# A change to a kernel

A Trainium2 kernel in raw Bass. Each change is traced through the code before it is run; then its result is given, and at the end why.

## The inputs

From the reference program:

~~~python
kernel_name = 'mk_pixart_seq_d1_seqx_r4_8f379d'
~~~

The reference program's inputs, by name, type and shape:

~~~text
x: float32 [8, 512, 256]
cond_1024: float32 [8, 256]
ctx_1024: float32 [8, 64, 256]
L0_xcond_ln_gamma: float32 [256]
L0_xcond_ln_beta: float32 [256]
L0_xcond_Wq: float32 [256, 256]
L0_xcond_Wk: float32 [256, 256]
L0_xcond_Wv: float32 [256, 256]
L0_xcond_router_W: float32 [768, 3]
L0_xcond_router_b: float32 [3]
L0_xcond_e_w1: float32 [3, 768, 512]
L0_xcond_e_b1: float32 [3, 512]
L0_xcond_e_w2: float32 [3, 512, 256]
L0_xcond_e_b2: float32 [3, 256]
L0_xcond_gate_w1: float32 [768, 256]
L0_xcond_gate_b1: float32 [256]
L0_xcond_gate_w2: float32 [256, 256]
L0_xcond_gate_b2: float32 [256]
L0_xcond_out_w: float32 [256, 256]
L0_xcond_out_b: float32 [256]
~~~

## The kernel

This version passes the check below. Parts that the changes do not touch are left out, as marked.

~~~python
from contextlib import ExitStack
import concourse.bass as bass
from concourse import mybir
F32 = mybir.dt.float32
F32R = mybir.dt.float32r
ALU = mybir.AluOpType
ACT = mybir.ActivationFunctionType
AX_X = mybir.AxisListType.X
PART = 128
LN_EPS = 1e-05
SPLIT_PASSES = ((0, 0), (0, 1), (1, 0))
HI, LO = 0, 1
def build(nc, x, cond, ctx, ln_gamma, ln_beta, Wq, Wk, Wv, router_W, router_b,
          e_w1, e_b1, e_w2, e_b2, gate_w1, gate_b1, gate_w2, gate_b2, out_w, out_b, out):
    B, T, H = x.shape
    NP = ctx.shape[1]
    E, _, R = e_w1.shape
    KC = H // PART
    NT = T // PART
    GB = H // PART
    EB = R // PART
    NB = GB + E * EB
    NCOL = NB * PART
    RP = 4
    TURN0 = 1
    NPAIR = B // 2
    STACK0 = 3
    assert 2 * NP == PART and B * NP == 512 and T == 512 and KC == 2
    FIRST = [0] + [GB + EB * e for e in range(E)]
    COUNT = [GB] + [EB] * E
    COLS = [slice(f * PART, (f + n) * PART) for f, n in zip(FIRST, COUNT)]
    NG = 1 + E
    GROUP_OF = [g for g in range(NG) for _ in range(COUNT[g])]
    FIRST_NORM = (2, 3)
    NORM_SLOTS = ((8, 13), (7, 9)) + (B - 2) * ((4, 9),)
    SUM_SLOTS = ((), (10, 12)) + (B - 2) * ((10, 12),)
    QUADS = 4
    QROWS = PART // QUADS
    assert QUADS * KC * QROWS == H
    LAG = 2
    SLOTS = B * NB
    EARLY = 2
    es = ExitStack()
    with es:
        def sb(name, shape, dt=F32):
            return es.enter_context(nc.sbuf_tensor(name, shape, dt))
        def sem(name):
            return es.enter_context(nc.semaphore(name))
        NJ = T // QROWS
        HRING = 3
        SC = NP + 2 * RP
        VGAP = 16
        VCOL = VGAP + NCOL
        ROUTER = slice(GB * PART, GB * PART + RP)
        VCOLS = [slice(0, ROUTER.stop)] + [slice(VGAP + c.start, VGAP + c.stop) for c in COLS[1:]]
        VDST = [COLS[0]] + VCOLS[1:]
        NROWS = NB + 4 * KC + E * KC + B * KC
        ident = sb("ident", [PART, PART])
        ones8 = sb("ones8", [8, PART])
        zb = sb("zb", [PART, NB, B])
        cols = sb("cols", [PART, NROWS])
        part_red = sb("part_red", [NP, 2, NJ])
        whole_red = sb("whole_red", [NP, 2, NJ])
        w1n = sb("w1n", [PART, 2, KC, NCOL], F32R)
        w2 = sb("w2", [PART, 2, E * EB, H], F32R)
        gw2 = sb("gw2", [PART, 2, GB, H], F32R)
        vw = sb("vw", [PART, 2, NCOL], F32R)
        nx = sb("nx", [PART, 2, 2, KC, T], F32R)
        h = sb("h", [PART, HRING, 2, T], F32R)
        wT = sb("wT", [PART, 2, T], F32R)
        hf = sb("hf", [PART, 2, T])
        nxf = sb("nxf", [PART, KC, T])
        xn = sb("xn", [PART, NT, H])
        xq = sb("xq", [PART, NJ, H // QUADS])
        quad = sb("quad", [PART, NJ, H // QUADS])
        soft = sb("soft", [NP, T])
        wfull = sb("wfull", [NP, T])
        p_bc12 = sb("p_bc12", [PART, E - 1, T])
        qk_pair = sb("qk_pair", [PART, KC, B - STACK0, 2, NP], F32R)
        qkr = sb("qkr", [PART, 2, KC, STACK0, SC], F32R)
        vr = sb("vr", [PART, SC], F32R)
        ve = sb("ve", [PART, NT])
        vw_pair = sb("vw_pair", [PART, 2, VCOL], F32R)
        xhat0 = quad[:, :, :].rearrange("p j c -> p (j c)").rearrange("p (t h) -> p t h", t=NT)
        quad_blocks = quad[:, :, :].rearrange("p j (k a) -> p k j a", k=KC)
        xq_blocks = xq[:, :, :].rearrange("p j (k a) -> p k j a", k=KC)
        warm = h[:, HRING - 1, LO, 0:2 * PART]
        nxf_blocks = nxf[:, :, :].rearrange("p k (j b) -> p k j b", b=QROWS)
        soft_blocks = soft[:, :].rearrange("p (j a) -> p j a", a=QROWS)
        logit_blocks = soft_blocks[0:QROWS, :, :]
        b2o = sb("b2o", [PART, KC, E])
        gb2_half = sb("gb2_half", [PART, KC])
        silu_of_one = sb("silu_of_one", [8, 1])
        rows = hf[0:NROWS, 0, 0:PART]
        RK = 3 * KC
        router_rows = hf[0:RK, 0, PART:PART + E * PART]
        gw2_raw = hf[:, 1, :].rearrange("p (k n) -> p k n", k=GB)
        C_B1, C_GAMMA, C_BETA = 0, NB, NB + KC
        C_B2 = C_BETA + KC
        C_COND = C_B2 + E * KC
        C_GB2 = C_COND + B * KC
        C_OUTB = C_GB2 + KC
        wr = sb("wr", [PART, 3 * KC, RP])
        rb_bc = sb("rb_bc", [8, E])
        lb = sb("lb", [8, RP])
        lb_diag = sb("lb_diag", [8, B, RP])
        lb_bc = sb("lb_bc", [PART, B, RP])
        stats = sb("stats", [PART, NT, 6])
        mv = sb("mv", [PART, NT, 2])
        rstd = sb("rstd", [PART, NT])
        minus_half = sb("minus_half", [PART, NT])
        red3 = sb("red3", [QROWS, 4, NJ])
        upper_red = red3[:, 0:2, :]
        lg = sb("lg", [QROWS, NJ, RP])
        lge = sb("lge", [QROWS, NJ, E])
        ph_pair = sb("ph_pair", [2 * QROWS, RP * NJ])
        ph, phT = ph_pair[0:QROWS, :], ph_pair[QROWS:2 * QROWS, :]
        ph_et = ph[:, 0:E * NJ].rearrange("p (e j) -> p j e", j=NJ)
        red_nx = sb("red_nx", [PART, E, NT])
        rg = sb("rg", [PART, KC, E - 1])
        CT = 32
        cond_cols = sb("cond_cols", [PART, KC, CT])
        betas = cond_cols[:, :, B:2 * B]
        z_rows = sb("z_rows", [PART, PART])
        lg_nx = sb("lg_nx", [QROWS, NJ, E])
        prod = nxf[:, :, :].rearrange("p k n -> p (k n)").rearrange("p (t i c) -> p t i c", t=NT, i=KC)
        xn_parts = xn[:, :, :].rearrange("p t (i c) -> p t i c", i=KC)
        rdiff_dram = nc.dram_tensor("rdiff_dram", [E - 1, H], F32, kind="Internal").ap()
        xhat_dram = nc.dram_tensor("xhat_dram", [T, H], F32, kind="Internal").ap()
        prob_dram = nc.dram_tensor("prob_dram", [RP, T], F32, kind="Internal").ap()
        WORK = 5120 + 8
        gap = sb("gap", [PART, 8])
        raw = ExitStack()
        w1v = raw.enter_context(nc.sbuf_tensor("w1v", [PART, KC, VCOL], F32))
        vT = raw.enter_context(nc.sbuf_tensor("vT", [PART, KC, B * NP], F32))
        STAGES = 3
        stage = raw.enter_context(nc.sbuf_tensor("stage", [PART, STAGES, KC, 512], F32))
        work = raw.enter_context(nc.sbuf_tensor("work", [PART, WORK], F32))
# ... lines 139 to 159 left out
        HI_STAGE = (None, 2, 0, 1)
        stage_hi = sb("stage_hi", [PART, STAGES, KC, 512], F32R)
        kept = sb("kept", [PART, 3584])
        VGATE = VCOLS[0].stop
        HIGHS = KC * VGATE + KC * (B * NP - PART)
# ... lines 165 to 168 left out
        VREST = KC * (B * NP - PART)
# ... lines 170 to 172 left out
        VSPLITS = ("w1v1", "w1v3", "w1v2", "w1v0", "vT")
        VSPLIT = {n: i + 1 for i, n in enumerate(VSPLITS)}
        bank = [es.enter_context(nc.psum_tensor(f"bank{i}", [PART, 512], F32)) for i in range(8)]
        GT_BANK = (4, 6)
        PAIR_BANK = (7, 7, 7, 7)
        FIRST_PAIR_BANK = (4, 3, 7, 7)
        B2_BANK = 6
        ZBIAS_BANK = (2, 5, 7, 7)
        ZB, AB, MB = (0, 1, 2), (3, 4, 5), (6, 7)
        LAST_BANKS = (AB[2], MB[1], AB[0], AB[1])
# ... lines 183 to 217 left out
        s_h = sem("s_h")
        s_hlo = sem("s_hlo")
        s_w2f = sem("s_w2f")
        s_w2 = sem("s_w2")
# ... lines 222 to 232 left out
        def stage_of(kind, g):
            u = staged.index((kind, g))
            transfers = sum(1 if k == "c" else QUADS for k, _ in staged[u % STAGES:u + 1:STAGES])
            return u % STAGES, (s_stage[u % STAGES], 16 * transfers)
        FIRST_PLAN = {0: ["b2o","ewT0"], 1: ["zt1"], 2: ["b2+","rm_+"], 3: ["owhi","fold0","owlo","ewt1","shi2"], 4: ["zb2","zc2","px_","ehi1","slo2+","elo1+","pr_"], 5: ["zt2","za2"], 6: ["rb","ewt2","fold1","split3","ehi2","elo2+"], 7: ["xt","vwp3"], 8: ["fold2","nx","vsplit1"], 9: ["zb3","zc3","sc+","vsplit3"], 10: ["zt3","za3","vsplit2"], 11: ["ex+", "wg"], 12: ["whi+"], 13: ["wlo+"]}
        SECOND_PLAN = {0: ["lg_+"], 1: ["px_+"], 2: ["pr_", "vsplit0"], 3: ["vsplit4"], 4: ["nx"], 6: ["vwp0", "sc+"], 7: ["vwp1+"], 8: ["ex", "wg"], 9: ["vwp2+"], 10: ["wlo"], 11: ["whi", "vwp3"], 12: ["lg+"], 13: ["pr"]}
        THIRD_PLAN = {0: ["px_"], 2: ["nx"], 3: ["rs"], 5: ["sc"], 7: ["wg"], 8: ["ex"], 9: ["wlo"], 10: ["whi"], 11: ["lg"],
                      12: ["pr"], 13: ["px"]}
        EVEN_PLAN = {2: ["nx"], 3: ["rs"], 5: ["sc"], 7: ["wg"], 8: ["ex"], 9: ["wlo"], 10: ["whi"], 11: ["lg"], 12: ["pr"],
                     13: ["px"]}
        ODD_PLAN = {2: ["nx"], 3: ["vwp0", "rs"], 4: ["vwp1+"], 5: ["sc"], 7: ["vwp2", "wg"], 8: ["ex"], 9: ["wlo"],
                    10: ["whi"], 11: ["lg", "vwp3"], 12: ["pr"], 13: ["px"]}
        PLANS = (FIRST_PLAN, SECOND_PLAN, THIRD_PLAN)
        PE_STEPS = ("sc", "lg", "vwp", "b2", "fold", "zb", "zt")
        def plan(engine, b, j, when):
# ... lines 248 to 250 left out
            for now in at.get(j, ()) if nxt < B else ():
# ... lines 252 to 294 left out
                else:
# ... lines 296 to 298 left out
                    steps += [(f, *args) for f in post.get(engine, []) if when == late]
            if when == "post" and engine == "act" and j == GB + LAG - 1:
                steps.append(("gate_tanh", b))
            if when == "post" and engine == "act" and j == GB + LAG + 1:
                steps.append(("gate_factor", b))
            sums = []
# ... lines 305 to 320 left out
        def run_plan(steps, engine, b, j, when):
            for name, *args in plan(engine, b, j, when):
                steps[name](*args)
        PREP = {n: i + 1 for i, n in enumerate(
            ("wkT", "wqT", "pT0", "gT0", "pT1", "gT1", "qk0", "cols", "qk1", "vT0", "vT1", "lb", "lb_bc"))}
        PV = {n: i + 1 for i, n in enumerate(("wkT", "pT0", "pT1", "cols", "qk0", "qk1", "lb", "lb_bc"))}
        PA = {n: i + 1 for i, n in enumerate(("wqT", "pT0", "gT0", "pT1", "gT1", "qk0", "qk1", "vT0", "vT1"))}
        def x_written(b):
            return (s_x1w, 16) if b == TURN0 else (s_xhw, 16 * (b - TURN0))
        def x_turned(b):
            return (s_x1r, 16 * QUADS) if b == TURN0 else (s_xhr, 16 * QUADS * (b - TURN0))
        def quad_rows(v):
            if len(v.shape) == 2:
                return v.rearrange("(q k a) n -> k q a n", k=KC, a=QROWS)
            return v.rearrange("(q k a) -> k q a", k=KC, a=QROWS)
        def quad_cols(m):
            return m.rearrange("p (q k a) -> p k q a", k=KC, a=QROWS)
# ... lines 338 to 344 left out
        ROW_LOADS = len(small) + 2
        def load_router(eng):
            eng.dma_start(router_rows[0:KC, :].rearrange("k (q c) -> k q c", q=QUADS),
                          router_W[0:H, :].rearrange("(q k a) e -> k q (a e)", k=KC, a=QROWS)).then_inc(s_rows, 16)
            eng.dma_start(router_rows[KC:RK, :], router_W[H:3 * H, :].rearrange("(k p) e -> k (p e)", p=PART))\
                .then_inc(s_rows, 16)
        def load_expert_bias(eng):
            src = e_b2.rearrange("e (q k a) -> k e q a", k=KC, a=QROWS)
            for k in range(KC):
                dst = rows[C_B2 + k * E:C_B2 + (k + 1) * E, :].rearrange("e (q a) -> e q a", a=QROWS)
                eng.dma_start(dst, src[k]).then_inc(s_eb2, 16)
        def load_rows(eng, name):
            first, src = small[name]
            dst = rows[first:first + src.shape[0], :]
            if len(src.shape) == 3:
                dst = dst.rearrange("k (q a) -> k q a", a=QROWS)
            eng.dma_start(dst, src).then_inc(s_rows, 16)
        def quad_view(tokens, q):
            cols = slice(q * (H // QUADS), (q + 1) * (H // QUADS))
            return tokens.rearrange("(j b) h -> b j h", b=QROWS)[:, :, cols]
        def half_tokens(m):
            return slice(m * NJ // KC, (m + 1) * NJ // KC)
        def quad_of(tile, q):
            return tile[q * QROWS:(q + 1) * QROWS, :, :]
# ... lines 369 to 385 left out
            def load_x(b):
                if 1 <= b <= TURN0:
                    sp.wait_ge(s_xhat, b)
                elif b > TURN0:
                    sp.wait_ge(*x_written(b - 1))
                if b > STACK0:
                    sp.wait_ge(s_rsum, (E - 1) * (b - STACK0))
                by_rows = "(p t) h -> p t h" if b < TURN0 else "(t p) h -> p t h"
                sp.dma_start(xn[:, :, :], x[b].rearrange(by_rows, p=PART)).then_inc(s_x, 16)
            def load_xq(b):
                if b >= 1:
                    sp.wait_ge(s_out, 16 * QUADS * b)
                for q in range(QUADS):
                    sp.dma_start(quad_of(xq, q), quad_view(x[b], q)).then_inc(s_xq, 16)
            def store_p(b):
                sp.wait_ge(s_ph, b + 1)
                if b >= 1:
                    sp.wait_ge(s_pbc, 32 * b)
                sp.dma_start(prob_dram.rearrange("e (j b) -> (e j) b", b=QROWS).rearrange("(g c) b -> c g b", c=QROWS),
                             phT[:, :].rearrange("c (g b) -> c g b", b=QROWS)).then_inc(s_pw, 16)
            def load_p(b):
                sp.wait_ge(s_pw, 16 * (b + 1))
                if b >= 1:
                    sp.wait_ge(s_comb, 2 * E * b)
                else:
                    sp.wait_ge(s_owq, KC)
                sp.dma_start(p_bc[0], prob_dram[0].partition_broadcast(PART)).then_inc(s_pbc, 16)
                sp.dma_start(p_bc12[:, :, :].rearrange("p e t -> p (e t)"),
                             prob_dram[1:E].rearrange("e t -> (e t)").partition_broadcast(PART)).then_inc(s_pbc, 16)
            def first_layer(g, part):
                w = gate_w1 if g == 0 else e_w1[g - 1]
                return w[part * H:(part + 1) * H, :]
            def square(w):
                return w.rearrange("(k p) n -> p k n", p=PART)
            def load_w1v(g):
                sp.dma_start(w1v[:, :, VDST[g]], square(first_layer(g, 1))).then_inc(s_w1v[g], 16)
# ... lines 422 to 493 left out
            def store(b):
                sp.wait_ge(s_o, KC * (b + 1))
                for q in range(QUADS):
                    sp.dma_start(quad_view(out[b], q), quad_of(xq, q)).then_inc(s_out, 16)
            def store_half(b, m):
                sp.wait_ge(s_o, KC * b + m + 1)
                for q in range(QUADS // 2):
                    sp.dma_start(quad_view(out[b], q)[:, half_tokens(m), :],
                                 quad_of(xq, q)[:, half_tokens(m), :]).then_inc(s_out, 16)
# ... lines 503 to 533 left out
        def h_tile(s, part):
            return h[:, s % HRING, part, :]
        last_w2 = nxf[:, 0, 0:H]
        @blk.tensor
        def _(pe):
            readers = {}
            def take(i, last_reader=None):
                if i in readers:
                    pe.wait_ge(*readers[i])
                readers[i] = last_reader
                return bank[i]
            def split_product(dst, pairs, first=True, last=True):
                n = len(pairs) * len(SPLIT_PASSES)
                i = 0
                for lhs, rhs in pairs:
                    for a, c in SPLIT_PASSES:
                        mm = pe.matmul(dst, lhs(a), rhs(c), start=first and i == 0, stop=last and i == n - 1)
                        i += 1
                return mm
            def x_transpose(b):
                pe.wait_ge(s_xhat, b + 1)
                for k in range(KC):
                    dst = take(MB[k], (s_nf, KC * b + k + 1))
                    for t in range(NT):
                        mm = pe.transpose(dst[:, t:NT * PART:NT], xhat0[:, t, k * PART:(k + 1) * PART], ident[:, :])
                mm.then_inc(s_xT, 1)
# ... lines 560 to 580 left out
            def logits(b):
                pe.wait_ge(s_wT, b + 1)
                pe.wait_ge(s_vr, 32 * (b + 1))
                pe.matmul(bank[MB[0]][0:SC, :], vr[:, :], wT[:, b % 2, :], start=b >= STACK0, stop=True,
                          skip_group_check=True).then_inc(s_lg, 1)
# ... lines 586 to 626 left out
            def anchor_product(g):
                i, arrived = stage_of("c", g)
                pe.wait_ge(*arrived)
                dst = take(ZBIAS_BANK[g], (s_zb, g + 1))
                for k in range(KC):
                    for c in range(COUNT[g]):
                        mm = pe.matmul(dst[c * CT:(c + 1) * CT, 0:PART], cond_cols[:, k, :],
                                       stage[:, i, k, c * PART:(c + 1) * PART], start=k == 0, stop=k == KC - 1,
                                       skip_group_check=True)
                mm.then_inc(s_zbc, 1)
            def anchor_turn(g):
                pe.wait_ge(s_zcp, g + 1)
                n = COUNT[g] * CT
                pe.transpose(bank[ZBIAS_BANK[g]][:, PART:PART + n], z_rows[0:n, :], ident[0:n, 0:n]).then_inc(s_zbt, 1)
            def b2_product():
                pe.wait_ge(s_owq, KC)
                pe.wait_ge(s_pv, PV["cols"])
                dst = take(B2_BANK, (s_b2o, 1))
                for m in range(KC):
                    for k in range(KC):
                        mm = pe.matmul(dst[:, m * E:(m + 1) * E], ow_raw[:, k, m * PART:(m + 1) * PART],
                                       cols[:, C_B2 + k * E:C_B2 + (k + 1) * E], start=k == 0, stop=k == KC - 1)
                mm.then_inc(s_b2p, 1)
# ... lines 650 to 652 left out
            def prep(name, mm):
                nonlocal done
                done += 1
                assert PREP[name] == done
                mm.then_inc(s_prep, 1)
            def product(name, i, reader, lhs, rhs, n=B * NP, m=PART):
                dst = take(i, reader)
                for k in range(KC):
                    mm = pe.matmul(dst[0:m, 0:n], lhs(k), rhs(k), start=k == 0, stop=k == KC - 1)
                prep(name, mm)
            def turn(name, i, reader, raw):
                dst = take(i, reader)
                for j in range(KC):
                    for k in range(KC):
                        mm = pe.transpose(dst[:, j * H + k:(j + 1) * H:KC], raw[:, k, j * PART:(j + 1) * PART], ident[:, :])
                prep(name, mm)
            def keep_busy(n):
                for _ in range(n):
                    pe.matmul(bank[7][:, 0:2 * PART], warm[:, 0:PART], warm, start=True, stop=True)
            pe.wait_ge(s_warm, 1)
            keep_busy(12)
            pe.wait_ge(s_pool0, 2)
            pe.wait_ge(s_wk, 16)
            turn("wkT", 0, (s_pv, PV["wkT"]), wk_raw)
            pe.wait_ge(s_wq, 16)
            turn("wqT", 1, (s_pa, PA["wqT"]), wq_raw)
            def context(n):
                pe.wait_ge(s_ctx[n], 16)
                for k in range(KC):
                    dst = take(2 + k, (s_pa, PA[f"pT{n}"]) if k else (s_pv, PV[f"pT{n}"]))
                    for t in range(2):
                        mm = pe.transpose(dst[:, t:2 * PART:2], ctx_raw[:, 2 * n + t, k * PART:(k + 1) * PART], ident[:, :])
                prep(f"pT{n}", mm)
            def weight_product(i):
                dst = take(GT_BANK[i], (s_pa, PA[f"gT{i}"]))
                for j in range(KC):
                    for k in range(KC):
                        mm = pe.matmul(dst[:, j * PART:(j + 1) * PART], wkT[:, k, j * PART:(j + 1) * PART],
                                       quad_cols(wqT[:, k, :])[:, i, :, :], start=k == 0, stop=k == KC - 1)
                prep(f"gT{i}", mm)
            keep_busy(2)
            context(0)
            pe.wait_ge(s_pv, PV["wkT"])
            pe.wait_ge(s_pa, PA["wqT"])
            weight_product(0)
            context(1)
            weight_product(1)
            def keys(i):
                product(f"qk{i}", i, (s_pv, PV[f"qk{i}"]),
                        lambda j: gT[:, j, i * PART:(i + 1) * PART], lambda j: pT[:, j, :])
            def values(j):
                product(f"vT{j}", 2 + j, (s_pa, PA[f"vT{j}"]), lambda k: wv_raw[:, k, j * PART:(j + 1) * PART],
                        lambda k: pT[:, k, :])
            pe.wait_ge(s_pv, PV["pT1"])
            pe.wait_ge(s_pa, PA["pT1"])
            keys(0)
            pe.wait_ge(s_rows, 16 * ROW_LOADS)
            pe.wait_ge(s_eb2, 16 * KC)
            dst = take(5, (s_pv, PV["cols"]))
            pe.transpose(dst[:, 0:NROWS], rows, ident[0:NROWS, 0:NROWS])
            for e in range(E):
                mm = pe.transpose(dst[:, NROWS + e * RK:NROWS + (e + 1) * RK], router_rows[:, e:E * PART:E],
                                  ident[0:RK, 0:RK])
            prep("cols", mm)
            pe.wait_ge(s_pa, PA["gT1"])
            keys(1)
            pe.wait_ge(s_wv, 16)
            values(0)
            x_transpose(0)
            values(1)
            pe.wait_ge(s_pv, PV["cols"])
            pe.wait_ge(s_betas, 1)
            dst = take(5, (s_pv, PV["lb"]))
            for k in range(KC):
                pe.matmul(dst[0:B, 0:RP], cond_cols[:, k, 0:B], wr[:, 2 * KC + k, :], start=k == 0, stop=False)
            for k in range(KC):
                mm = pe.matmul(dst[0:B, 0:RP], betas[:, k, :], wr[:, k, :], start=False, stop=k == KC - 1)
            prep("lb", mm)
            pe.wait_ge(s_pv, PV["qk1"])
            pe.wait_ge(s_pool0, 7)
            scores(0)
            anchor_product(0)
            pe.wait_ge(s_pv, PV["lb"])
            prep("lb_bc", pe.matmul(take(5, (s_pv, PV["lb_bc"]))[:, 0:B * RP], ones8[:, :],
                                    lb_diag[:, :, :].rearrange("p b c -> p (b c)"), start=True, stop=True))
            pe.wait_ge(s_pa, PA["vT1"])
            pair_product(0, 0)
            anchor_turn(0)
            pair_product(0, 1)
            def first_layer_nx(s):
                b, j = divmod(s, NB)
                g = GROUP_OF[j]
                if b == 0 and j == FIRST[g]:
                    pe.wait_ge(s_w1hi, g + 1)
                    pe.wait_ge(s_w1lo, g + 1)
                if j == 0:
                    pe.wait_ge(s_nlo, KC * (b + 1))
                    pe.wait_ge(s_nhi, KC * (b + 1))
                if s == SLOTS - 1:
                    pe.wait_ge(s_h, 2 * (s - 2))
                dst = (bank[ZB[s % 3]] if s >= 3 else take(ZB[s % 3]))[:, :]
                block = slice(j * PART, (j + 1) * PART)
                split_product(dst, [(lambda part, k=k: w1n[:, part, k, block],
                                     lambda part, k=k: nx[:, b % 2, part, k, :]) for k in range(KC)], last=False)
            def first_layer_evidence(s):
                b, j = divmod(s, NB)
                g = GROUP_OF[j]
                if j == 0:
                    pe.wait_ge(s_wT, b + 1)
                if j == FIRST[g]:
                    pe.wait_ge(s_dup[g], 32 * (b + 1))
                for part in (HI, LO):
                    mm = pe.matmul(bank[ZB[s % 3]][:, :], vw[:, part, j * PART:(j + 1) * PART],
                                   wT[:, b % 2, :], start=False, stop=part == LO)
                mm.then_inc(s_z, 1)
            def second_half(s, m):
                b, j = divmod(s, NB)
                g = GROUP_OF[j]
                c = j - FIRST[g]
                place = AB[(2 * (NG * b + g) + m) % 3]
                if c == 0:
                    take(place, (s_tg, 2 * b + m + 1) if g == 0 else (s_comb, 2 * (E * b + g - 1) + m + 1))
                half = slice(m * PART, (m + 1) * PART)
                for i, (w, a) in enumerate(SPLIT_PASSES):
                    lhs = gw2[:, w, c, half] if g == 0 else w2[:, w, j - GB, half]
                    mm = pe.matmul(bank[place][:, :], lhs, h_tile(s, a), start=c == 0 and i == 0,
                                   stop=c == COUNT[g] - 1 and i == 2)
                return mm
            def second_layer(s):
                b, j = divmod(s, NB)
                g = GROUP_OF[j]
                c = j - FIRST[g]
                pe.wait_ge(s_hlo, s + 1)
                if b == 0 and g == 0 and c == 0:
                    pe.wait_ge(s_gwhi, GB)
                    pe.wait_ge(s_gwlo, GB)
                if b == 0 and g > 0 and c % 2 == 0:
                    pe.wait_ge(s_flo, 2 * (g - 1) + c // 2 + 1)
                    pe.wait_ge(s_fhi, 2 * (g - 1) + c // 2 + 1)
                for m in range(KC):
                    mm = second_half(s, m)
                    if m == 0 and c == COUNT[g] - 1:
                        mm.then_inc(s_acc, 1)
                if c == COUNT[g] - 1:
                    mm.then_inc(s_acc, 1)
                else:
                    mm.then_inc(s_w2, 1)
            def last_group():
                for p, place in enumerate(LAST_BANKS):
                    m, i = divmod(p, 2)
                    half = slice(m * PART, (m + 1) * PART)
                    tokens = slice(i * T // 2, (i + 1) * T // 2)
                    o = take(place)[:, tokens]
                    for s in range(SLOTS - EB, SLOTS - 1):
                        pe.wait_ge(s_h, 2 * (s + 1))
                        for n, (w, a) in enumerate(((HI, HI), (LO, HI), (HI, LO))):
                            if a == LO:
                                pe.wait_ge(s_hlo, s + 1)
                            pe.matmul(o, w2[:, w, s - (B - 1) * NB - GB, half], h_tile(s, a)[:, tokens],
                                      start=s == SLOTS - EB and n == 0, stop=False)
                    pe.wait_ge(s_w2f, 1)
                    pe.wait_ge(s_h, 2 * SLOTS - 1)
                    pe.matmul(o, last_w2[:, half], hf[:, (SLOTS - 1) % 2, tokens], start=False, stop=True)\
                      .then_inc(s_acc, 1)
            first_layer_nx(0)
            first_layer_nx(1)
            anchor_product(1)
            pair_product(0, 2)
            for s in range(SLOTS + LAG):
                b, j = divmod(s, NB)
                if s < SLOTS:
                    if s == 0:
                        first_layer_evidence(s)
                        logits(0)
                    run_plan(steps, "pe", b, j, "pre")
                    if s >= EARLY:
                        first_layer_nx(s)
                    run_plan(steps, "pe", b, j, "mid")
                    if s > 0:
                        first_layer_evidence(s)
                if LAG <= s < SLOTS - EB + LAG:
                    second_layer(s - LAG)
            last_group()
        def h_free(eng, s):
            b, j = divmod(s, NB)
            g = GROUP_OF[j]
            if j == FIRST[g] + COUNT[g] - 1:
                eng.wait_ge(s_acc, 2 * (NG * b + g + 1))
            else:
                eng.wait_ge(s_w2, s + 1 - (NG * b + g))
        @blk.scalar
        def _(act):
# ... lines 845 to 847 left out
            def nx_hi(b):
                if b == 1:
                    act.wait_ge(s_fold, 2 * E)
                for k in range(KC):
                    act.wait_ge(s_nf, KC * b + k + 1)
                    if b >= 2 and k == 0:
                        act.wait_ge(s_z, NB * (b - 1))
                    act.copy(nx[:, b % 2, HI, k, :], nxf[:, k, :]).then_inc(s_nhi, 1)
            def score_low(b):
                act.wait_ge(s_sc, b + 1)
                act.wait_ge(s_wT, b)
                act.copy(wfull[:, :], bank[MB[0]][NP:2 * NP, :]).then_inc(s_sclow, 1)
            def exp(b):
                act.wait_ge(s_d, b + 1)
                act.activation(soft[:, :], soft[:, :], ACT.Exp, scale=H ** -0.5).then_inc(s_e, 1)
            def w_hi(b):
                act.wait_ge(s_wc, b + 1)
                if b >= 2:
                    act.wait_ge(s_z, NB * (b - 1))
                act.copy(wT[0:NP, b % 2, :], wfull[:, :]).then_inc(s_whi, 1)
            def exp_router(b):
                act.wait_ge(s_d3, b + 1)
                act.activation(lge[:, :, :], lg[:, :, 0:E], ACT.Exp).then_inc(s_e3, 1)
            def pair_hi(pair, g):
                act.wait_ge(s_vwp, NG * pair + g + 1)
                if pair >= 1:
                    act.wait_ge(s_dup[g], 32 * 2 * pair)
                    if g == 0:
                        act.wait_ge(s_vr, 32 * 2 * pair)
                src = bank[(PAIR_BANK if pair else FIRST_PAIR_BANK)[g]]
                act.copy(vw_pair[:, HI, VCOLS[g]], src[:, 0:VCOLS[g].stop - VCOLS[g].start]).then_inc(s_phi, 1)
            def out_hi():
                act.wait_ge(s_owq, KC)
                act.copy(ow[HI], ow_raw).then_inc(s_owhi, 1)
            def ew_hi(e):
                act.wait_ge(s_ewT, e + 1)
                act.copy(ew[HI], ewT).then_inc(s_ehi, 1)
            def fold_hi(e):
                for i in range(2):
                    act.wait_ge(s_fold, 2 * e + i + 1)
                    act.copy(w2[:, HI, e * EB + 2 * i:e * EB + 2 * i + 2, :].rearrange("p i h -> p (i h)"),
                             bank[MB[i]][:, :]).then_inc(s_fhi, 1)
            def gate_tanh(b):
                if b == 0:
                    act.wait_ge(s_b2o, 1)
                else:
                    act.wait_ge(s_base, KC * b)
                for m in range(KC):
                    u = 2 * NG * b + m
                    act.wait_ge(s_acc, u + 1)
                    act.activation(tg[:, m, :], bank[AB[u % 3]][:, :], ACT.Tanh, scale=0.5,
                                   bias=gb2_half[:, m:m + 1]).then_inc(s_tg, 1)
            def gate_factor(b):
                for m in range(KC):
                    act.wait_ge(s_tg, KC * b + m + 1)
                    act.activation(tg[:, m, :], tg[:, m, :], ACT.Copy, bias=1.0).then_inc(s_gate, 1)
            def w1_hi(g):
                i, arrived = stage_of("n", g)
                act.wait_ge(*arrived)
                act.copy(w1n[:, HI, :, COLS[g]], stage[:, i, :, 0:COUNT[g] * PART]).then_inc(s_w1hi, 1)
# ... lines 908 to 917 left out
            def z_copy(g):
                n = COUNT[g] * CT
                act.wait_ge(s_zbc, g + 1)
                if g >= 1:
                    act.wait_ge(s_zbt, g)
                act.copy(z_rows[0:n, :], bank[ZBIAS_BANK[g]][0:n, 0:PART]).then_inc(s_zcp, 1)
            def z_add(g):
                act.wait_ge(s_zbt, g + 1)
                z = bank[ZBIAS_BANK[g]][:, PART:PART + COUNT[g] * CT].rearrange("p (j c) -> p j c", c=CT)[:, :, 0:B]
                for c in range(COUNT[g]):
                    block = FIRST[g] + c
                    ins = act.activation(zb[:, block, :], z[:, c, :], ACT.Identity, bias=cols[:, C_B1 + block:C_B1 + block + 1])
                ins.then_inc(s_zb, 1)
# ... lines 931 to 933 left out
            def prep(name, dst, i):
                act.wait_ge(s_prep, PREP[name])
                act.copy(dst, bank[i][:, :]).then_inc(s_pa, 1)
            def keys_hi(i):
                act.wait_ge(s_prep, PREP[f"qk{i}"])
                src = bank[i][:, :].rearrange("p (b n) -> p b n", b=B)
                act.copy(qkr[:, HI, i, :, 0:NP], src[:, 0:STACK0, :])
                act.copy(qk_pair[:, i, :, HI, :], src[:, STACK0:, :]).then_inc(s_pa, 1)
            prep("wqT", wqT.rearrange("p k n -> p (k n)"), 1)
            def context_copy(n):
                act.wait_ge(s_prep, PREP[f"pT{n}"])
                act.copy(pT[:, 1, n * 2 * PART:(n + 1) * 2 * PART], bank[3][:, 0:2 * PART]).then_inc(s_pa, 1)
            def weight_copy(i):
                act.wait_ge(s_prep, PREP[f"gT{i}"])
                act.copy(gT[:, :, i * PART:(i + 1) * PART],
                         bank[GT_BANK[i]][:, 0:H].rearrange("p (j c) -> p j c", j=KC)).then_inc(s_pa, 1)
# ... lines 950 to 975 left out
            pair_hi(0, 2)
            for s in range(SLOTS):
                b, j = divmod(s, NB)
                run_plan(steps, "act", b, j, "pre")
# ... lines 980 to 987 left out
                act.activation(hf[:, s % 2, :], z, ACT.Silu, bias=zb[:, j, b:b + 1]).then_inc(s_h, 1)
                if HRING <= s < SLOTS - 1:
                    h_free(act, s - HRING)
                if s < SLOTS - 1:
                    act.activation(h_tile(s, HI), z, ACT.Silu, bias=zb[:, j, b:b + 1]).then_inc(s_h, 1)
                run_plan(steps, "act", b, j, "post")
# ... lines 994 to 999 left out
        def _(dve):
            chain = 0
            def link(ins):
                nonlocal chain
                chain += 1
                ins.then_inc(s_vc, 1)
                dve.wait_ge(s_vc, chain)
# ... lines 1007 to 1028 left out
            def affine(b, k, src):
                dve.tensor_scalar(nxf[:, k, :], src, cols[:, C_GAMMA + k:C_GAMMA + k + 1],
                                  cols[:, C_BETA + k:C_BETA + k + 1], ALU.mult, ALU.add).then_inc(s_nf, 1)
            def nx_full(b):
                dve.wait_ge(s_xT, b + 1)
                if b >= 1:
                    dve.wait_ge(s_nhi, KC * b)
                    dve.wait_ge(s_nlo, KC * b)
                for k in range(KC):
                    affine(b, k, bank[MB[k]][:, :])
            def x_turn(b):
                dve.wait_ge(*x_turned(b))
                dve.wait_ge(s_nhi, KC * b)
                dve.wait_ge(s_nlo, KC * b)
                dve.transpose(nxf_blocks, quad_blocks).then_inc(s_turn, 1)
                dve.wait_ge(s_turn, b - TURN0 + 1)
                for k in range(KC):
                    affine(b, k, nxf[:, k, :])
            def y_turn(b):
                dve.wait_ge(s_y, KC * (b + 1))
                dve.transpose(quad_blocks, acc_blocks).then_inc(s_yq, 1)
            def nx_lo(b):
                if b >= 2:
                    dve.wait_ge(s_z, NB * (b - 1))
                for k in range(KC):
                    dve.wait_ge(s_nhi, KC * b + k + 1)
                    dve.tensor_tensor(nx[:, b % 2, LO, k, :], nxf[:, k, :],
                                      nx[:, b % 2, HI, k, :].bitcast(F32), ALU.subtract).then_inc(s_nlo, 1)
            def over_last(v, n):
                return v.unsqueeze(2).broadcast_to([v.shape[0], NJ, n])
            def both_halves(kind, op):
                link(dve.tensor_copy(upper_red[:, kind, :], part_red[QROWS:NP, kind, :]))
                link(dve.tensor_tensor(whole_red[0:QROWS, kind, :], part_red[0:QROWS, kind, :], upper_red[:, kind, :], op))
# ... lines 1062 to 1074 left out
            def weights(b):
                dve.wait_ge(s_e, b + 1)
                link(dve.tensor_reduce(part_red[:, 1, :], soft_blocks, AX_X, ALU.add))
                both_halves(1, ALU.add)
                link(dve.reciprocal(whole_red[0:QROWS, 1, :], whole_red[0:QROWS, 1, :]))
                link(dve.tensor_copy(whole_red[QROWS:NP, 1, :], whole_red[0:QROWS, 1, :]))
                link(dve.tensor_tensor(soft_blocks, soft_blocks, over_last(whole_red[:, 1, :], QROWS), ALU.mult))
                dve.transpose(wfull[:, :], soft[:, :]).then_inc(s_wc, 1)
            def w_lo(b):
                if b >= 2:
                    dve.wait_ge(s_z, NB * (b - 1))
                dve.wait_ge(s_whi, b + 1)
                dve.tensor_tensor(wT[NP:PART, b % 2, :], wfull[:, :], wT[0:NP, b % 2, :].bitcast(F32),
                                  ALU.subtract).then_inc(s_wT, 1)
            def logit_turn(b):
                dve.wait_ge(s_lg, b + 1)
                dve.transpose(soft[0:QROWS, :], bank[MB[0]][NP:NP + QROWS, :]).then_inc(s_lgq, 1)
# ... lines 1092 to 1104 left out
            def router_rows():
                for k in range(KC):
                    ins = dve.tensor_scalar(rg[:, k, :], wr[:, k, 1:E], wr[:, k, 0:1],
                                            cols[:, C_GAMMA + k:C_GAMMA + k + 1], ALU.subtract, ALU.mult)
                ins.then_inc(s_rg, 1)
# ... lines 1110 to 1120 left out
            def router_shift(b):
                for q in range(QUADS):
                    rows = slice(q * QROWS, (q + 1) * QROWS)
                    ins = dve.tensor_tensor(lg_nx[:, q:NJ:QUADS, :], red_nx[rows, :, :].rearrange("p e t -> p t e"),
                                            lb_bc[rows, b, 0:E].unsqueeze(1).broadcast_to([QROWS, NT, E]), ALU.add)
                link(ins)
# ... lines 1127 to 1136 left out
            def pair_lo(pair, g):
                dve.wait_ge(s_phi, NG * pair + g + 1)
                src = bank[(PAIR_BANK if pair else FIRST_PAIR_BANK)[g]]
                dve.tensor_tensor(vw_pair[:, LO, VCOLS[g]], src[:, 0:VCOLS[g].stop - VCOLS[g].start],
                                  vw_pair[:, HI, VCOLS[g]].bitcast(F32), ALU.subtract).then_inc(s_plo, 1)
            def ew_turn(e):
                i, arrived = stage_of("w2", e)
                dve.wait_ge(*arrived)
                if e >= 1:
                    dve.wait_ge(s_fold, 2 * e)
                raw = stage[:, i, :, :].rearrange("p k n -> p (k n)").rearrange("p (j k b) -> p k j b", k=KC, b=QROWS)
                dve.transpose(ewT.rearrange("p k (j a) -> p k j a", a=QROWS), raw).then_inc(s_ewT, 1)
            def out_lo():
                dve.wait_ge(s_owhi, 1)
                dve.tensor_tensor(ow[LO], ow_raw, ow[HI].bitcast(F32), ALU.subtract).then_inc(s_owlo, 1)
            def ew_lo(e):
                dve.wait_ge(s_ehi, e)
                dve.tensor_tensor(ew[LO], ewT, ew[HI].bitcast(F32), ALU.subtract).then_inc(s_elo, 1)
            def fold_lo(e):
                for i in range(2):
                    dve.wait_ge(s_fhi, 2 * e + i + 1)
                    blocks = slice(e * EB + 2 * i, e * EB + 2 * i + 2)
                    dve.tensor_tensor(w2[:, LO, blocks, :].rearrange("p i h -> p (i h)"), bank[MB[i]][:, :],
                                      w2[:, HI, blocks, :].rearrange("p i h -> p (i h)").bitcast(F32),
                                      ALU.subtract).then_inc(s_flo, 1)
            def w1_lo(g):
                i, _ = stage_of("n", g)
                dve.wait_ge(s_w1hi, g + 1)
                dve.tensor_tensor(w1n[:, LO, :, COLS[g]], stage[:, i, :, 0:COUNT[g] * PART],
                                  w1n[:, HI, :, COLS[g]].bitcast(F32), ALU.subtract).then_inc(s_w1lo, 1)
            def z_bias(g):
                blocks = slice(FIRST[g], FIRST[g] + COUNT[g])
                dve.wait_ge(s_zbt, g + 1)
                z = bank[ZBIAS_BANK[g]][:, PART:PART + COUNT[g] * CT].rearrange("p (j c) -> p j c", c=CT)[:, :, 0:B]
                dve.tensor_tensor(zb[:, blocks, :], z,
                                  cols[:, C_B1 + FIRST[g]:C_B1 + FIRST[g] + COUNT[g]].unsqueeze(2)
                                  .broadcast_to([PART, COUNT[g], B]), ALU.add).then_inc(s_zb, 1)
            def b2_out():
                dve.tensor_scalar(gb2_half[:, :], cols[:, C_GB2:C_GB2 + KC], 0.5, None, ALU.mult)
                dve.wait_ge(s_b2p, 1)
                dve.tensor_tensor(b2o[:, :, :], bank[B2_BANK][:, 0:KC * E].rearrange("p (m e) -> p m e", e=E),
                                  cols[:, C_OUTB:C_OUTB + KC].unsqueeze(2).broadcast_to([PART, KC, E]),
                                  ALU.add).then_inc(s_b2o, 1)
            def v_lo(n):
                name = "vT" if n == NG else f"w1v{n}"
                dve.wait_ge(s_vhi, VSPLIT[name])
                if n == NG:
                    src, lo, hi = vT[:, :, PART:], vT_lo[:, :, PART:], vT_hi
                else:
                    dve.wait_ge(s_vwp, n + 1)
                    src, lo, hi = w1v[:, :, VCOLS[n]], w1v_lo[:, :, VCOLS[n]], w1v_hi[n]
                dve.tensor_tensor(lo, src, hi.bitcast(F32), ALU.subtract).then_inc(s_vlo, 1)
# ... lines 1189 to 1194 left out
            def prep(name, ins):
                nonlocal done
                done += 1
                assert PV[name] == done
                ins.then_inc(s_pv, 1)
            def prep_copy(name, dst, i, n=512):
                dve.wait_ge(s_prep, PREP[name])
                prep(name, dve.tensor_copy(dst, bank[i][:, 0:n]))
            def keys_lo(i):
                dve.wait_ge(s_pa, PA[f"qk{i}"])
                src = bank[i][:, :].rearrange("p (b n) -> p b n", b=B)
                dve.tensor_tensor(qkr[:, LO, i, :, 0:NP], src[:, 0:STACK0, :], qkr[:, HI, i, :, 0:NP].bitcast(F32), ALU.subtract)
                prep(f"qk{i}", dve.tensor_tensor(qk_pair[:, i, :, LO, :], src[:, STACK0:, :],
                                                 qk_pair[:, i, :, HI, :].bitcast(F32), ALU.subtract))
            def gate_lo():
                for k in range(GB):
                    dve.wait_ge(s_gwhi, k + 1)
                    hi, lo = (gw2[:, part, k, :].rearrange("p (m q a) -> p m q a", m=KC, a=QROWS) for part in (HI, LO))
                    dve.tensor_tensor(lo, quad_cols(gw2_raw[:, k, :]), hi.bitcast(F32), ALU.subtract)                       .then_inc(s_gwlo, 1)
# ... lines 1214 to 1251 left out
            w1_lo(1)
            logit_turn(0)
            pair_lo(0, 2)
            gate_lo()
            def expert(b, g, m, dst, weight):
                u = 2 * (NG * b + g) + m
                dve.wait_ge(s_acc, u + 1)
                dve.scalar_tensor_tensor(dst[:, m, :], bank[AB[u % 3]][:, :], b2o[:, m, g - 1:g], weight,
                                         ALU.add, ALU.mult).then_inc(s_comb, 1)
            def first_expert(b, m):
                if b == 0:
                    dve.wait_ge(s_b2o, 1)
                dve.wait_ge(s_pbc, 32 * (b + 1))
                expert(b, 1, m, acc, p_bc[0])
            def second_expert(b, m):
                if b == B - 1:
                    dve.wait_ge(s_tgq, m + 1)
                expert(b, 2, m, tmp, tg[:, m, :] if b == B - 1 else p_bc[1])
            def third_expert(b, m):
                dve.wait_ge(s_tgp, KC * b + m + 1)
                dve.wait_ge(s_pair, KC * b + m + 1)
                expert(b, E, m, tmp, tgp[m])
            def add_base(b):
                for m in range(KC):
                    dve.wait_ge(s_base, KC * b + m + 1)
                    dve.wait_ge(s_comb, 2 * (E * b + E - 1) + m + 1)
                    dve.tensor_tensor(acc[:, m, :], acc[:, m, :], tmp[:, m, :], ALU.add).then_inc(s_y, 1)
            def last_turn(src):
                link(dve.transpose(quad_blocks, src))
            def first_done():
                dve.wait_ge(s_base, KC * B)
                dve.wait_ge(s_o, KC * (B - 1))
                last_turn(acc_blocks)
            def second_done():
                dve.wait_ge(s_comb, 2 * (E * (B - 1) + 2))
                last_turn(tmp_blocks)
            def add_turned(m=None):
                dve.wait_ge(s_xq, 16 * QUADS * B)
                tokens = slice(0, NJ) if m is None else half_tokens(m)
                link(dve.tensor_tensor(xq[:, tokens, :], xq[:, tokens, :], quad[:, tokens, :], ALU.add))
            def last_expert():
                b = B - 1
                u = 2 * (NG * b + E)
                for p, place in enumerate(LAST_BANKS):
                    m, i = divmod(p, 2)
                    js = half_tokens(i)
                    tokens = slice(js.start * QROWS, js.stop * QROWS)
                    dve.wait_ge(s_tgp, KC * b + m + 1)
                    dve.wait_ge(s_acc, u + p + 1)
                    link(dve.scalar_tensor_tensor(acc[:, m, tokens], bank[place][:, tokens], b2o[:, m, E - 1:E],
                                                  tgp[m][:, tokens], ALU.add, ALU.mult))
                    link(dve.transpose(quad_blocks[:, m, js, :], acc_blocks[:, m, js, :]))
                    ins = dve.tensor_tensor(xq_blocks[:, m, js, :], xq_blocks[:, m, js, :], quad_blocks[:, m, js, :],
                                            ALU.add)
                    if m == 0:
                        link(ins)
                    else:
                        ins.then_inc(s_o, 1)
            for s in range(SLOTS + LAG):
                b, j = divmod(s, NB)
                if s < SLOTS:
                    run_plan(steps, "dve", b, j, "pre")
                if s >= LAG:
                    b2, j2 = divmod(s - LAG, NB)
                    g = GROUP_OF[j2]
                    group_done = j2 == FIRST[g] + COUNT[g] - 1
                    for m in range(KC if group_done else 0):
                        if g == 1:
                            first_expert(b2, m)
                        if g == 2:
                            second_expert(b2, m)
                        if g == 3 and b2 < B - 1:
                            third_expert(b2, m)
                if s < SLOTS:
                    run_plan(steps, "dve", b, j, "mid")
                if s < SLOTS - 1:
                    dve.wait_ge(s_h, 2 * (s + 1))
                    if s >= HRING:
                        h_free(dve, s - HRING)
                    dve.tensor_tensor(h_tile(s, LO), hf[:, s % 2, :], h_tile(s, HI).bitcast(F32),
                                      ALU.subtract).then_inc(s_hlo, 1)
                if s >= LAG:
                    if group_done and g == 3 and b2 < B - 1:
                        add_base(b2)
                    if group_done and g == 3 and b2 == B - 1:
                        last_expert()
                if s == SLOTS - NB + 3:
                    dve.wait_ge(s_nhi, KC * B)
                    dve.tensor_tensor(last_w2, w2[:, HI, E * EB - 1, :].bitcast(F32), w2[:, LO, E * EB - 1, :].bitcast(F32),
                                      ALU.add).then_inc(s_w2f, 1)
                if s == SLOTS - 5:
                    first_done()
                if s == SLOTS - 4:
                    add_turned()
                if s == SLOTS - 3:
                    second_done()
                if s in (SLOTS - 2, SLOTS - 1):
                    add_turned(s - SLOTS + 2)
                if s < SLOTS:
                    run_plan(steps, "dve", b, j, "post")
        @blk.gpsimd
        def _(pool):
            def reciprocal_std(b):
                pool.wait_ge(s_ve, b + 1)
                if b >= 1:
                    pool.wait_ge(s_xhat, b)
                pool.tensor_tensor(rstd[:, :], ve[:, :], minus_half[:, :], ALU.pow).then_inc(s_rstd, 1)
            def residual(b):
                pool.wait_ge(s_yq, b + 1)
                pool.wait_ge(s_xq, 16 * QUADS * (b + 1))
                for m in range(KC):
                    tokens = half_tokens(m)
                    pool.tensor_tensor(xq[:, tokens, :], xq[:, tokens, :], quad[:, tokens, :], ALU.add)\
                        .then_inc(s_o, 1)
            def gate_third(b):
                pool.wait_ge(s_gate, KC * (b + 1))
                pool.wait_ge(s_pbc, 32 * (b + 1))
                pool.wait_ge(s_comb, 2 * (E * b + 1))
                for m in range(KC):
                    pool.tensor_tensor(tgp[m], tg[:, m, :], p_bc[E - 1], ALU.mult).then_inc(s_tgp, 1)
            def gated_pair(b):
                for m in range(KC):
                    pool.wait_ge(s_comb, 2 * (E * b + 1) + m + 1)
                    pool.tensor_tensor(acc[:, m, :], acc[:, m, :], tmp[:, m, :], ALU.add).then_inc(s_pair, 1)
                    pool.wait_ge(s_pair, KC * b + m + 1)
                    pool.tensor_tensor(acc[:, m, :], acc[:, m, :], tg[:, m, :], ALU.mult).then_inc(s_base, 1)
            def gated_last(b):
                for m in range(KC):
                    pool.tensor_tensor(acc[:, m, :], acc[:, m, :], tg[:, m, :], ALU.mult).then_inc(s_base, 1)
                for m in range(KC):
                    pool.wait_ge(s_base, KC * b + m + 1)
                    pool.tensor_tensor(tg[:, m, :], tg[:, m, :], p_bc[1], ALU.mult).then_inc(s_tgq, 1)
            def router_out():
                pool.wait_ge(s_rg, 1)
                for e in range(E - 1):
                    rows = rdiff_dram[e].rearrange("(q k a) -> q a k", q=QUADS, a=QROWS)
                    for q in range(QUADS):
                        pool.dma_start(rows[q], rg[q * QROWS:(q + 1) * QROWS, :, e],
                                       allow_slow_non_contiguous=True).then_inc(s_rgw, 16)
            def router_in():
                pool.wait_ge(s_vwp, NG)
                pool.wait_ge(s_fold, 2 * E)
                pool.wait_ge(s_rgw, 16 * (E - 1) * QUADS)
                for e in range(E - 1):
                    pool.dma_start(rdiff[e], rdiff_dram[e].partition_broadcast(PART).rearrange("p (i c) -> p i c", i=KC))\
                        .then_inc(s_rload, 16)
            pool.memset(minus_half[:, :], -0.5)
            pool.memset(ident[:, :], 0.0).then_inc(s_pool0, 1)
            pool.wait_ge(s_pool0, 1)
            pool.affine_select(out=ident[:, :], in_=ident[:, :], compare_op=ALU.not_equal, fill=1.0, base=0,
                               pattern=[[-1, PART]], channel_multiplier=1).then_inc(s_pool0, 1)
            pool.memset(wr[:, :, :], 0.0).then_inc(s_pool0, 1)
            pool.wait_ge(s_pool0, 3)
            load_expert_bias(pool)
            pool.dma_start(rb_bc[:, :], router_b.partition_broadcast(8)).then_inc(s_wr, 16)
            reciprocal_std(0)
            pool.wait_ge(s_pv, PV["cols"])
            pool.tensor_copy(w1v[:, :, ROUTER], wr[:, KC:2 * KC, :]).then_inc(s_pool0, 1)
            wr_nx = wr[:, 0:KC, :].unsqueeze(2).broadcast_to([PART, KC, STACK0, RP])
            router = slice(NP, NP + RP)
            pool.tensor_copy(qkr[:, HI, :, :, router], wr_nx).then_inc(s_pool0, 1)
            pool.memset(qkr[:, :, :, :, NP + RP:SC].rearrange("p a k b c -> p (a k b) c").bitcast(F32), 0.0)\
                .then_inc(s_pool0, 1)
            pool.wait_ge(s_pool0, 6)
            pool.tensor_tensor(qkr[:, LO, :, :, router], wr_nx, qkr[:, HI, :, :, router].bitcast(F32),
                               ALU.subtract).then_inc(s_pool0, 1)
            pool.wait_ge(s_pv, PV["qk1"])
            pool.dma_start(gw2_raw, gate_w2.rearrange("(k p) n -> p k n", p=PART)).then_inc(s_gw2, 16)
            pool.wait_ge(s_prep, PREP["vT1"])
            for k in range(KC):
                pool.dma_start(ow_in[:, k, :], quad_rows(out_w)[k]).then_inc(s_ow, 16)
            pool.wait_ge(s_ow, 16 * KC)
            pool.wait_ge(s_prep, PREP["wqT"])
            for k in range(KC):
                pool.tensor_copy(ow_raw[:, k, :].rearrange("p (m q a) -> p m q a", m=KC, a=QROWS),
                                 quad_cols(ow_in[:, k, :])).then_inc(s_owq, 1)
            reciprocal_std(1)
            turn_x(pool, 1)
            router_out()
            for b in range(B):
                if b >= 1:
                    residual(b - 1)
                if b <= 1:
                    gate_third(b)
                if b + 2 < B:
                    reciprocal_std(b + 2)
                if b >= 2:
                    gate_third(b)
# ... lines 1440 to 1446 left out
_INS = ["x", "cond_1024", "ctx_1024", "L0_xcond_ln_gamma", "L0_xcond_ln_beta", "L0_xcond_Wq", "L0_xcond_Wk",
# ... lines 1448 to 1450 left out
def kernel(**inputs):
# ... lines 1452 to 1457 left out
    for name in _INS:
        a = _np.ascontiguousarray(inputs[name])
        arrays[f"in_{name}_dram"] = a
        args.append(nc.dram_tensor(f"in_{name}_dram", a.shape, _mybir.dt.from_np(a.dtype), kind="ExternalInput").ap())
    shape = tuple(inputs["x"].shape)
    args.append(nc.dram_tensor("out_0_dram", shape, _mybir.dt.float32, kind="ExternalOutput").ap())
# ... lines 1464 to 1467 left out
~~~

## The check

Each version is built for the chip and then run in the instruction-level simulator with its race detector on. The run must end, and the outputs must be finite and agree with the reference within bounds. A version can fail by a data race, a semaphore race, a deadlock, NaN or inf, wrong values, a read of memory that it has not written, or a refusal by the build. The simulator fills memory that was never written with NaN and refuses most reads of bytes that still belong to an earlier tile.

## Change 1, to the kernel above

~~~diff
--- before.py
+++ after.py
@@ -37,7 +37,7 @@
     QUADS = 4
     QROWS = PART // QUADS
     assert QUADS * KC * QROWS == H
-    LAG = 2
+    LAG = 3
     SLOTS = B * NB
     EARLY = 2
     es = ExitStack()
~~~

### Trace

1. The diff has one hunk: `LAG = 2` becomes `LAG = 3`. It touches:
   - the PE call `second_layer(s - LAG)` and its range;
   - the DVE expert schedule `divmod(s - LAG, NB)`;
   - the ACT positions of `gate_tanh` and `gate_factor`;
   - both loop ends, `SLOTS + LAG`.

   Constants: KC=2 gives H=256 and GB=2. `2*NP == 128` gives NP=64, so B=8. `third_expert` runs at g == 3 and uses index E, so E=3. `fold_hi` fills two blocks for each of two i, so EB=4. NB=2+12=14 and SLOTS=112. `FIRST` is 0, 2, 6, 10.

2. H ring. ACT and DVE write `h_tile(s, ...)` after `h_free(s - 3)`. The release comes from `second_layer(s-3)`, which PE now issues in trip s after `first_layer_evidence(s)`. Can this close a cycle? `second_layer(s-3)` waits `s_hlo >= s-2`, which is the low half of slot s-3, an older slot. At s=3 it needs slot 0 only. The ring of three holds slots s-3 to s-1, so there is no cycle here.

3. Gate positions. `gate_tanh` now sits at j = 4 post, and `s_acc` for the gate group comes from `second_layer(14b+1)` in PE trip 14b+4. PE reaches that without slot 5. `gate_factor` moves to j = 6. The take for expert 1 happens in PE trip 14b+5, after tanh at ACT slot 4. These waits close.

4. ZB banks. `first_layer_nx(s)` uses `bank[ZB[s % 3]] if s >= 3 else take(ZB[s % 3])`, so from s=3 on it has no wait of its own, and its first matmul has start=True. The earlier contents are slot s-3, which ACT reads twice through `z` (hf and `h_tile(s, HI)`). What orders those reads before the overwrite?
   - With LAG 2, PE trip s-1 ran `second_layer(s-3)`, whose `s_hlo >= s-2` follows DVE's `s_h >= 2*(s-2)`. Both ACT reads of slot s-3 were therefore complete.
   - With LAG 3, trip s-1 runs `second_layer(s-4)`, whose wait is `s_hlo >= s-3`. That covers slot s-4 only. `second_layer(s-3)` comes after `first_layer_nx(s)`.

5. Middle trip: s=34 (b=2, j=6), bank ZB[1]. The previous writer and readers belong to slot 31. The last per-slot PE wait is in trip 33, `second_layer(30)`: `s_hlo >= 31`, which implies `s_h >= 62`. Slot 31's second activation brings `s_h` to 64. The printed THIRD_PLAN has no entry for j=6, and the b=2 entries for j=5 and j=7 name `sc`, `wg`. `scores` and parts of `plan` are left out, so their waits are unknown.

6. Could some PE step supply the missing order everywhere? It would have to do so in every trip, and `first_layer_evidence` waits on `s_dup` only at group starts and on `s_wT` at j=0. The accumulator takes occur at c == 0 and wait for older groups' combines. Trips 8 to 10 of a late batch give PE only `ex`, `wlo`, `whi`, which are not in `PE_STEPS`. At s=37 (j=9), PE knows slot 33 through `second_layer(33)` in trip 36, while ACT's reads of slot 34 are unordered against the write to ZB[1]. The Trainium skill says that two different engines on one PSUM bank and quadrant at once collide and that the hardware does not arbitrate, so this is a PE-write against an ACT-read hazard.

7. The only explicit guard is `if s == SLOTS - 1: pe.wait_ge(s_h, 2 * (s - 2))`, which covers one trip, s=111. All the other trips relied on the lag of two.

8. Tail on DVE. `second_done()` is fixed at s == SLOTS-3 = 109 and waits `s_comb >= 2*(21+2) = 46`. Group 2's last slot is 98+9=107, so `second_expert(7, m)` now runs at s=110, after that wait on the same engine. At s=109 the completed experts give 42+2=44. DVE is the printed incrementer of `s_comb`, so it waits for its own later instruction: a hang on every schedule, late in the run.

9. `first_done` at s=107 waits `s_base >= 16`. First experts run at s = 98+5+3 = 106, so that wait can be met. The last group starts from slot 108; its `last_expert` runs at s=114, inside `range(SLOTS + LAG)`.

10. Two faults stand. The missing order on the ZB banks exists from the early slots in the semaphore graph, whatever the timing, and a race detector meets it many batches before slot 109. The `s_comb` hang is certain too but comes later; it would be the first symptom only if the detector passed the overlapping-by-order accesses. The forecast is a data race on a ZB PSUM bank, with the deadlock as the runner-up.

Verdict before the run: it fails with a data race (chance of passing: 2 in 100).

### Result

The version failed with a data race.

~~~text
PsumBankConflict: PSUM bank conflict (core 0): PE WRITE(bank0) and the earlier Activation READ(bank0) both use PSUM bank 0, partitions 0-31, and nothing orders them: the earlier instruction is Activation instruction #82 and engine PE is only synchronized with Activation instructions through #80.
Prior Instruction I-2969 : ACT Activation wait:S[s_w2]>=5 out=[dt.float32r@h_set:[[3072, 128], [1, 512]]] in=[dt.float32@bank0_set:[[512, 128], [1, 512]], dt.float32@zb_set+72:[[112, 128], [1, 1]], 1, 0] func=ActivationFunctionType.Silu  update:S[s_h]++1
Current Instruction I-947 :  PE Matmult out=[dt.float32@bank0_set:[[512, 128], [1, 512]]] in=[dt.float32r@nx_set:[[4096, 128], [1, 512]], dt.float32r@w1n_set+1536:[[7168, 128], [1, 128]]] start_tensor_calc=True stop_tensor_calc=False tile_size=(128, 128) tile_position=(0, 0) 
~~~

## Trying a fix

Step 4 holds: Activation #82 (`zb`+72, slot 9) reads bank0, and PE, synchronized through #80, overwrites it for slot 12 (`w1n`+1536). `first_layer_nx` must wait for slot s-3 itself. Step 8's `s_comb` hang also holds: `second_done` must follow `second_expert`, now at s=110.

~~~diff
--- before.py
+++ after.py
@@ -749,5 +749,5 @@
                     pe.wait_ge(s_nlo, KC * (b + 1))
                     pe.wait_ge(s_nhi, KC * (b + 1))
-                if s == SLOTS - 1:
+                if s >= 3:
                     pe.wait_ge(s_h, 2 * (s - 2))
                 dst = (bank[ZB[s % 3]] if s >= 3 else take(ZB[s % 3]))[:, :]
@@ -1344,5 +1344,5 @@
                 if s == SLOTS - 4:
                     add_turned()
-                if s == SLOTS - 3:
+                if s == SLOTS - EB + LAG - 1:
                     second_done()
                 if s in (SLOTS - 2, SLOTS - 1):
~~~

`s_h >= 2 * (s - 2)` counts both reads of slot s-3, and those need only `second_layer(s-6)`, so no cycle forms. `second_done` at s=110 follows its experts and precedes both half additions. The main risk is a left-out DVE position for `y_turn`: `add_base` now ends trip 2 of the next batch, so an earlier turn would wait for its own engine. A left-out Pool order could also hang. Chance of passing: 60 in 100.

The patched version passed the check.

The run confirms that the two hunks together pass; it tests neither alone, and the patched version was not run on a chip. The patch cures the missing order and gives up nothing of `LAG = 3`. "those need only `second_layer(s-6)`" is too narrow: Activation's slot s-3 also needs PE's finished product for that slot. The feared left-out positions of `y_turn` and Pool did not hang. `first_done` stays pinned at `SLOTS - 5`, trip 107: at a lag of 4 it would still follow the first experts of that trip, and from a lag of 5 on it would need moving. At a lag of 4 `second_done` would stand at s=111, after the half addition at s=110, so the half additions would need moving first.

## Why change 1 failed

A PE write to a PSUM bank and quadrant must be ordered after the last Activation read of that bank and quadrant. For s >= 3 `take` is skipped, so before the change the previous trip's `second_layer(s-3)` protected the bank, except at s=111, where the explicit guard did: at s=12, `s_hlo >= 10` implied `s_h >= 20`. A wait of DVE on its own count must follow the instruction that supplies it. A chip is exposed too: the Trainium skill's PSUM page says that a TensorE write and a ScalarE read on one bank and quadrant at once raise `PSUM_COLLISION`.

The trace in hindsight. Steps 4 and 6 decided it, with the right cause.

Step 4, "from s=3 on it has no wait of its own": read as the whole function, this is false. It waits at j == 0, at b=0 group starts and at s=111; none of these covers s=12.

Step 7, "All the other trips relied on the lag of two": false at least for s=0 to 2, which overwrite no earlier slot, and for trips that the gate's take, named next, covers.

Step 6, the accumulator takes "wait for older groups' combines": false for the second half of expert 1. Its accumulator bank last held the gate's first half, so its take waits on `s_tg`. With `LAG = 3` that take is in trip 14b+5 and waits for a tanh that Activation issues after slot 14b+4.

Step 5 missed this take: in trip 33 it waits for `s_tg >= 5`, which follows Activation's slot 32, so both reads of slot 31 are ordered before the write at s=34. Step 5's example is therefore not exposed. The example of step 6, s=37, has no such take before it, and the result shows the fault itself at slot 12.

Step 8's hang recounts correctly, but no run showed it. The patched version lacks it, since `SLOTS - EB + LAG - 1` is 110, and `second_done()` stands after that trip's experts.

To carry over. When a software-pipeline lag grows, recount for every ring of reused buffers, PSUM banks included, which wait before the reuse covers the last reader, and recheck tail steps pinned to fixed slots against the shifted work they wait for.
